# A change to a kernel

A Trainium2 kernel in Tile for eight cores. Each change is traced through the code before it is run; then its result is given, and at the end why.

## The inputs

From the reference program:

~~~python
kernel_name = 'mk_prb_d1_jaxref_r4_309c20'
def setup_float32(seed: int=0):
    np.random.seed(seed)
    _w = jnp.asarray
    def _L0_attn_setup():
        import jax, jax.numpy as jnp
        import numpy as np
        B, T, C = (8, 256, 512)
        def wkv(time_decay, time_first, k, v):
            w = -jnp.exp(time_decay)
            u = time_first
            b, t, c = k.shape
            k_t = jnp.transpose(k, (1, 0, 2))
            v_t = jnp.transpose(v, (1, 0, 2))
            def step(carry, kv):
                p, q, o = carry
                kt, vt = kv
                no = jnp.maximum(o, u + kt)
                A = jnp.exp(o - no)
                Bc = jnp.exp(u + kt - no)
                y = (A * p + Bc * vt) / (A * q + Bc)
                no2 = jnp.maximum(w + o, kt)
                A2 = jnp.exp(w + o - no2)
                B2 = jnp.exp(kt - no2)
                return ((A2 * p + B2 * vt, A2 * q + B2, no2), y)
            init = (jnp.zeros((b, c), k.dtype), jnp.zeros((b, c), k.dtype), jnp.full((b, c), -1e+38, k.dtype))
            _, y = jax.lax.scan(step, init, (k_t, v_t))
            return jnp.transpose(y, (1, 0, 2))
        key = jax.random.key(0)
        k1, k2, k3, k4, k5 = jax.random.split(key, 5)
        x = jax.random.normal(k1, (B, T, C), dtype=jnp.float32)
        W_rvk = jax.random.normal(k2, (3 * C, C), dtype=jnp.float32) / np.sqrt(C).astype(np.float32)
        W_out = jax.random.normal(k3, (C, C), dtype=jnp.float32) / np.sqrt(C).astype(np.float32)
        time_decay = jax.random.normal(k4, (C,), dtype=jnp.float32) * 0.1
        time_first = jax.random.normal(k5, (C,), dtype=jnp.float32) * 0.1
        return {'x': x, 'W_rvk': W_rvk, 'W_out': W_out, 'time_decay': time_decay, 'time_first': time_first}
    _L0_attn_in = _L0_attn_setup()
    def _L0_ffn_setup():
        import jax, jax.numpy as jnp
        import numpy as np
        B, S, H = (2, 512, 512)
        INTER = 256
        N_ROUTED = 8
        ZERO = 4
        TOTAL = N_ROUTED + ZERO
        TOP_K = 2
        SCALE = 1.5
        key = jax.random.key(0)
        k0, k1, k2, k3, k4, k5 = jax.random.split(key, 6)
        w = 0.02
        return {'hidden_states': jax.random.normal(k0, (B, S, H), jnp.float32), 'classifier_w': jax.random.normal(k1, (TOTAL, H), jnp.float32) * w, 'e_score_correction_bias': jax.random.normal(k2, (TOTAL,), jnp.float32) * w, 'gate_w': jax.random.normal(k3, (N_ROUTED, INTER, H), jnp.float32) * w, 'up_w': jax.random.normal(k4, (N_ROUTED, INTER, H), jnp.float32) * w, 'down_w': jax.random.normal(k5, (N_ROUTED, H, INTER), jnp.float32) * w}
    _L0_ffn_in = _L0_ffn_setup()
    _d = {'L0_attn_x': _L0_attn_in['x'], 'L0_attn_W_rvk': _L0_attn_in['W_rvk'], 'L0_attn_W_out': _L0_attn_in['W_out'], 'L0_attn_time_decay': _L0_attn_in['time_decay'], 'L0_attn_time_first': _L0_attn_in['time_first'], 'L0_ffn_classifier_w': _L0_ffn_in['classifier_w'], 'L0_ffn_e_score_correction_bias': _L0_ffn_in['e_score_correction_bias'], 'L0_ffn_gate_w': _L0_ffn_in['gate_w'], 'L0_ffn_up_w': _L0_ffn_in['up_w'], 'L0_ffn_down_w': _L0_ffn_in['down_w']}
    _x0 = _d['L0_attn_x']
    _d['L0_attn_x'] = jax.random.normal(jax.random.fold_in(jax.random.key(0), 1), (1, 2048, 512), dtype=_x0.dtype)
    del _x0
    return _d
def setup_inputs():
    return {k: jnp.asarray(v).astype(jnp.bfloat16) for k, v in setup_float32(0).items()}
~~~

## The kernel

This version passes the check below.

~~~python
from concourse import mybir
import concourse.bass as bass
from concourse.kernels.custom_comms.operand import get_peer_info
from concourse.libnrt import PhysicalAddress
from concourse.masks import make_identity
from concourse.replica_groups import logical_to_physical_core_id
AX = ("core_a", "core_b", "hbm")
ACT = mybir.ActivationFunctionType
ALU = mybir.AluOpType
ENG = mybir.EngineType
X = mybir.AxisListType.X
BF = mybir.dt.bfloat16
F32 = mybir.dt.float32
NEG = -1e38
T = 256
NE = 8
def input_shard_spec():
    return {"L0_attn_x": (None, AX, None)}
def kernel(tc, ins, outs):
    nc = tc.nc
    with (
        tc.sbuf_pool(name="c", bufs=1) as cp,
        tc.sbuf_pool(name="wk", bufs=3) as wk,
        tc.psum_pool(name="po", bufs=1) as po,
        tc.psum_pool(name="pg", bufs=2) as pg,
        tc.psum_pool(name="pm", bufs=2) as pm,
    ):
        with tc.manual_schedule(engines={ENG.PE, ENG.Activation, ENG.DVE}):
            body(tc, nc, ins, outs, cp, wk, po, pg, pm)
def body(tc, nc, ins, outs, cp, wk, po, pg, pm):
    V, S, G, PE = nc.vector, nc.scalar, nc.gpsimd, nc.tensor
    out = outs[0]
    x = ins["L0_attn_x"]
    w_rvk, w_out = ins["L0_attn_W_rvk"], ins["L0_attn_W_out"]
    gw, uw, dw = ins["L0_ffn_gate_w"], ins["L0_ffn_up_w"], ins["L0_ffn_down_w"]
    cw, eb = ins["L0_ffn_classifier_w"], ins["L0_ffn_e_score_correction_bias"]
    td, tf = ins["L0_attn_time_decay"], ins["L0_attn_time_first"]
    xr = x[0].rearrange("(a p) d -> p a d", p=128)
    xs = [cp.tile([128, 512], BF, name=f"xs{a}") for a in range(2)]
    nc.sync.dma_start(out=xs[0][:], in_=xr[:, 0, :])
    S.dma_start(out=xs[1][:], in_=xr[:, 1, :])
    small = cp.tile([12, 512], BF, name="small")
    tdf = cp.tile([8, 128], BF, name="tdf")
    S.dma_start(out=tdf[0:4, :], in_=td[:].rearrange("(a p) -> a p", p=128))
    S.dma_start(out=tdf[4:8, :], in_=tf[:].rearrange("(a p) -> a p", p=128))
    S.dma_start(out=small[:], in_=cw[:, :])
    ebb = cp.tile([128, 12], BF, name="ebb")
    S.dma_start(out=ebb[:], in_=eb[:].unsqueeze(0).to_broadcast([128, 12]))
    S.preload_act_table(ACT.Exp)
    wpr = [cp.tile([128, 4, 512], BF, name=f"wpr{i}") for i in range(3)]
    wo = cp.tile([128, 4, 512], BF, name="wo")
    for i in (2, 1, 0):
        nc.sync.dma_start_transpose(wpr[i][:], w_rvk[i * 512 : (i + 1) * 512, :])
    gt = [cp.tile([128, 4, 512], BF, name=f"gt{e}") for e in range(NE // 2)]
    ut = [cp.tile([128, 4, 512], BF, name=f"ut{e}") for e in range(NE // 2)]
    dt_ = [cp.tile([128, 2, 1024], BF, name=f"dt{e}") for e in range(NE // 2)]
    def load_g(e):
        nc.sync.dma_start_transpose(gt[e][:], gw[2 * e : 2 * e + 2].rearrange("e i h -> (e i) h"))
    def load_u(e):
        nc.sync.dma_start_transpose(ut[e][:], uw[2 * e : 2 * e + 2].rearrange("e i h -> (e i) h"))
    def load_d(e):
        nc.sync.dma_start_transpose(dt_[e][:], dw[2 * e : 2 * e + 2].rearrange("e h i -> (e h) i"))
    load_g(0)
    load_u(0)
    load_d(0)
    ident = cp.tile([128, 128], BF, name="ident")
    junk = cp.tile([128, 512], BF, name="junk")
    V.memset(junk[:], 1.0)
    make_identity(nc, ident[:])
    eps = cp.tile([128, 2], F32, name="eps")
    G.memset(eps[:], -0.5)
    revt = cp.tile([128, T], F32, name="revt")
    G.iota(revt[:], pattern=[[-1, T]], base=T - 1, channel_multiplier=0, allow_small_or_imprecise_dtypes=True)
    fwdt = cp.tile([128, T], F32, name="fwdt")
    G.iota(fwdt[:], pattern=[[1, T]], base=1, channel_multiplier=0, allow_small_or_imprecise_dtypes=True)
    iota12 = cp.tile([128, 12], F32, name="iota12")
    G.iota(iota12[:], pattern=[[1, 12]], base=0, channel_multiplier=0, allow_small_or_imprecise_dtypes=True)
    for i in range(9):
        pj = pm.tile([128, 512], F32, name="pt")
        PE.matmul(pj[:], junk[:, 0:128], junk[:], start=True, stop=True)
    st = cp.tile([128, 2, 6], F32, name="st")
    mv = [cp.tile([128, 2], F32, name=f"mv{a}") for a in range(2)]
    rstd = [cp.tile([128, 1], F32, name=f"rstd{a}") for a in range(2)]
    vare = [cp.tile([128, 1], F32, name=f"vare{a}") for a in range(2)]
    xn = [cp.tile([128, 512], BF, name=f"xn{a}") for a in range(2)]
    for a in range(2):
        V.bn_stats(out=st[:, a, :], in_=xs[a][:])
        V.bn_aggr(out=mv[a][:], in_=st[:, a, :])
        V.tensor_scalar_add(vare[a][:], mv[a][:, 1:2], 1e-5)
        G.tensor_tensor(out=rstd[a][:], in0=vare[a][:], in1=eps[:, 0:1], op=ALU.pow)
    pt = pm.tile([128, 4, 256], BF, name="pt")
    PE.transpose(pt[:, 0, 16:24], tdf[0:8, :], ident[0:8, 0:8])
    for c in range(4):
        PE.transpose(pt[:, c, 0:12], small[0:12, c * 128 : (c + 1) * 128], ident[0:12, 0:12])
    tdt = cp.tile([128, 8], F32, name="tdt")
    cwt = cp.tile([128, 4, 12], BF, name="cwt")
    V.tensor_copy(tdt[:], pt[:, 0, 16:24])
    V.tensor_scalar(out=xn[0][:], in0=xs[0][:], scalar1=mv[0][:, 0:1], scalar2=rstd[0][:], op0=ALU.subtract, op1=ALU.mult)
    V.tensor_copy(cwt[:], pt[:, :, 0:12])
    V.tensor_scalar(out=xn[1][:], in0=xs[1][:], scalar1=mv[1][:, 0:1], scalar2=rstd[1][:], op0=ALU.subtract, op1=ALU.mult)
    wdec = cp.tile([128, 4], F32, name="wdec")
    nwdec = cp.tile([128, 4], F32, name="nwdec")
    hu = cp.tile([128, 4], F32, name="hu")
    S.activation(nwdec[:], tdt[:, 0:4], ACT.Exp)
    S.mul(wdec[:], nwdec[:], -1.0)
    G.tensor_tensor(out=hu[:], in0=nwdec[:], in1=tdt[:, 4:8], op=ALU.subtract)
    G.tensor_scalar_mul(hu[:], hu[:], 0.5)
    dk = cp.tile([128, 4, T], F32, name="dk")
    dkf = cp.tile([128, 4, T], F32, name="dkf")
    tab = cp.tile([128, 3, 16], F32, name="tab")
    mytab = cp.tile([128, 3, 8], F32, name="mytab")
    G.memset(tab[:], 0.0)
    G.iota(tab[:, 0, 0:7], pattern=[[-T, 7]], base=6 * T, channel_multiplier=0, allow_small_or_imprecise_dtypes=True)
    G.memset(tab[:, 1, 0:7], 1.0)
    G.memset(tab[:, 2, 7:16], NEG)
    pid = G.partition_id()
    G.tensor_copy(mytab[:], tab[:, :, bass.ds(7 - pid, 8)])
    xnt = cp.tile([128, 4, T], BF, name="xnt")
    pts = [pm.tile([128, 4, 256], BF, name="pt") for _ in range(2)]
    for a in range(2):
        for c in range(4):
            PE.transpose(pts[c // 2][:, c % 2, a * 128 : (a + 1) * 128], xn[a][:, c * 128 : (c + 1) * 128], ident[:])
    S.activation(dk[:, 0, :], revt[:], ACT.Copy, scale=wdec[:, 0:1])
    V.tensor_copy(xnt[:, 0:2, :], pts[0][:, 0:2, :])
    S.copy(xnt[:, 2:4, :], pts[1][:, 0:2, :])
    ksb = cp.tile([128, 4, T], F32, name="ksb")
    vsb = cp.tile([128, 4, T], BF, name="vsb")
    thr = cp.tile([128, 4, T], BF, name="thr")
    def proj(i, h):
        ps = pg.tile([128, 2, T], F32, name="gu"[h])
        for j in range(2):
            d0 = (2 * h + j) * 128
            for c in range(4):
                PE.matmul(ps[:, j, :], wpr[i][:, c, d0 : d0 + 128], xnt[:, c, :], start=(c == 0), stop=(c == 3))
        return ps
    for c in range(1, 4):
        S.activation(dk[:, c, :], revt[:], ACT.Copy, scale=wdec[:, c : c + 1])
    for h in range(2):
        ps = proj(2, h)
        S.copy(ksb[:, 2 * h : 2 * h + 2, :], ps[:])
    lg = pm.tile([128, 4, 128], F32, name="pt")
    for a in range(2):
        for c in range(4):
            PE.matmul(lg[:, a, 0:12], xnt[:, c, a * 128 : (a + 1) * 128], cwt[:, c, :], start=(c == 0), stop=(c == 3))
    for h in range(2):
        ps = proj(1, h)
        S.copy(vsb[:, 2 * h : 2 * h + 2, :], ps[:])
    summ = cp.tile([128, 3, 4], F32, name="summ")
    nego = cp.tile([128, 4], F32, name="nego")
    kd = cp.tile([128, 4, T], F32, name="kd")
    ke = cp.tile([128, 4, T], F32, name="ke")
    scr = cp.tile([128, T], F32, name="scr")
    for c in range(4):
        V.tensor_tensor_reduce(out=kd[:, c, :], in0=ksb[:, c, :], in1=dk[:, c, :], scale=1.0, scalar=NEG, op0=ALU.add, op1=ALU.max, accum_out=summ[:, 0, c : c + 1])
        if c % 2:
            V.tensor_scalar_mul(nego[:, c - 1 : c + 1], summ[:, 0, c - 1 : c + 1], -1.0)
    for c in range(4):
        S.activation(ke[:, c, :], kd[:, c, :], ACT.Exp, bias=nego[:, c : c + 1], accum_out=summ[:, 1, c : c + 1])
    mx = cp.tile([128, 2], F32, name="mx")
    pr = cp.tile([128, 2, 12], F32, name="pr")
    sm = cp.tile([128, 2], F32, name="sm")
    bi = cp.tile([128, 2, 12], F32, name="bi")
    m8 = cp.tile([128, 2, 8], F32, name="m8")
    i8 = cp.tile([128, 2, 8], mybir.dt.uint32, name="i8")
    i8f = cp.tile([128, 2, 8], F32, name="i8f")
    wt = cp.tile([128, 2, 12], F32, name="wt")
    wt2 = cp.tile([128, 2, 12], F32, name="wt2")
    wtb = cp.tile([128, 2, 8], BF, name="wtb")
    wz = cp.tile([128, 2], F32, name="wz")
    V.tensor_reduce(out=mx[:], in_=lg[:, 0:2, 0:12], axis=X, op=ALU.max, negate=True)
    for a in range(2):
        S.activation(pr[:, a, :], lg[:, a, 0:12], ACT.Exp, bias=mx[:, a : a + 1], accum_out=sm[:, a : a + 1])
    for c in range(4):
        V.tensor_tensor_reduce(out=scr[:], in0=ke[:, c, :], in1=vsb[:, c, :], scale=1.0, scalar=0.0, op0=ALU.mult, op1=ALU.add, accum_out=summ[:, 2, c : c + 1])
    allsum = cp.tile([128, 8, 12], F32, name="allsum")
    with tc.collective(replica_groups=[list(range(8))], shared_outs=[allsum[:]], sems=1) as cc:
        (recv,) = cc.sems
        cc.remote_dma_broadcast_einops(allsum[:], summ[:].rearrange("p a b -> p (a b)"), remote_sem=recv, repeat="R p f -> S p R f")
        cc.wait_inc(recv, 16, acquire=[allsum[:]])
    for e in range(1, NE // 2):
        load_g(e)
        load_u(e)
        load_d(e)
        if e == 2:
            nc.sync.dma_start_transpose(wo[:], w_out[:, :])
    kw = cp.tile([128, 4, T], F32, name="kw")
    for c in range(4):
        S.activation(kw[:, c, :], ksb[:, c, :], ACT.Identity, bias=nwdec[:, c : c + 1])
    for h in range(2):
        ps = proj(0, h)
        S.activation(thr[:, 2 * h : 2 * h + 2, :], ps[:], ACT.Tanh, scale=0.5)
    for c in range(4):
        S.activation(dkf[:, c, :], fwdt[:], ACT.Copy, scale=wdec[:, c : c + 1])
    V.reciprocal(sm[:], sm[:])
    for a in range(2):
        V.tensor_scalar_mul(pr[:, a, :], pr[:, a, :], sm[:, a : a + 1])
    V.tensor_add(bi[:], pr[:], ebb[:].unsqueeze(1).to_broadcast([128, 2, 12]))
    for a in range(2):
        V.max(out=m8[:, a, :], in_=bi[:, a, :])
    for a in range(2):
        V.max_index(out=i8[:, a, :], in_max=m8[:, a, :], in_values=bi[:, a, :])
    V.tensor_scalar_mul(pr[:], pr[:], 1.5)
    V.tensor_copy(i8f[:], i8[:])
    for a in range(2):
        V.scalar_tensor_tensor(out=wt[:, a, :], in0=iota12[:], scalar=i8f[:, a, 0:1], in1=pr[:, a, :], op0=ALU.is_equal, op1=ALU.mult)
        V.scalar_tensor_tensor(out=wt2[:, a, :], in0=iota12[:], scalar=i8f[:, a, 1:2], in1=pr[:, a, :], op0=ALU.is_equal, op1=ALU.mult)
    V.tensor_add(wt[:], wt[:], wt2[:])
    V.tensor_copy(wtb[:], wt[:, :, 0:8])
    V.tensor_reduce(out=wz[:], in_=wt[:, :, 8:12], axis=X, op=ALU.add)
    wbc = cp.tile([128, NE, T], BF, name="wbc")
    def bcast(e2):
        pb = pm.tile([128, 2, T], F32, name="pt")
        for j in range(2):
            for a in range(2):
                PE.matmul(pb[:, j, a * 128 : (a + 1) * 128], wtb[:, a, 2 * e2 + j : 2 * e2 + j + 1].to_broadcast([128, 128]), ident[:], start=True, stop=True)
        S.copy(wbc[:, 2 * e2 : 2 * e2 + 2, :], pb[:])
    oloc = cp.tile([128, 4, T + 1], F32, name="oloc")
    mloc = cp.tile([128, 4, T], F32, name="mloc")
    mc = cp.tile([128, 4, T], F32, name="mc")
    G.memset(oloc[:, :, 0], NEG)
    G.tensor_tensor(out=mc[:], in0=dkf[:], in1=ksb[:], op=ALU.subtract)
    for c in range(4):
        V.tensor_tensor_scan(out=oloc[:, c, 1:], data0=wdec[:, c : c + 1].to_broadcast([128, T]), data1=ksb[:, c, :], initial=NEG, op0=ALU.add, op1=ALU.max)
    G.tensor_tensor(out=mloc[:], in0=oloc[:, :, 0:T], in1=kw[:], op=ALU.subtract)
    acc = [po.tile([128, 512], F32, name=f"acc{a}") for a in range(2)]
    def gate_up(e, t0=0, n=T):
        pgt = pg.tile([128, 2, T], F32, name="g")
        put = pg.tile([128, 2, T], F32, name="u")
        for w, ps in ((gt[e // 2], pgt), (ut[e // 2], put)):
            for j in range(2):
                i0 = (e % 2) * 256 + j * 128
                for c in range(4):
                    PE.matmul(ps[:, j, 0:n], w[:, c, i0 : i0 + 128], xnt[:, c, t0 : t0 + n], start=(c == 0), stop=(c == 3))
        return e, pgt, put, t0, n
    def act_silu(e, pgt, put, t0, n, last=None):
        s = wk.tile([128, 2, T], BF, name="s")
        h = wk.tile([128, 2, T], BF, name="h")
        S.activation(s[:, :, 0:n], pgt[:, :, 0:n], ACT.Silu)
        V.tensor_mul(h[:, :, 0:n], put[:, :, 0:n], s[:, :, 0:n])
        if last is None and e < 2:
            return e, h, t0, n
        return weigh(e, h, t0, n, last)
    def weigh(e, h, t0, n, last=None):
        ac = wk.tile([128, 2, T], BF, name="ac")
        (last or G).tensor_tensor(out=ac[:, :, 0:n], in0=h[:, :, 0:n], in1=wbc[:, e, t0 : t0 + n].unsqueeze(1).to_broadcast([128, 2, n]), op=ALU.mult)
        return e, ac, t0, n
    def act_tanh(e, pgt, put, t0, n):
        th = wk.tile([128, 2, T], BF, name="th")
        ub = wk.tile([128, 2, T], BF, name="ub")
        h = wk.tile([128, 2, T], BF, name="h")
        ac = wk.tile([128, 2, T], BF, name="ac")
        S.activation(th[:], pgt[:], ACT.Tanh, scale=0.5)
        S.activation(ub[:], put[:], ACT.Copy, scale=0.5)
        V.scalar_tensor_tensor(out=h[:], in0=th[:], scalar=1.0, in1=pgt[:], op0=ALU.add, op1=ALU.mult)
        G.tensor_tensor(out=ub[:], in0=ub[:], in1=wbc[:, e, :].unsqueeze(1).to_broadcast([128, 2, T]), op=ALU.mult)
        V.tensor_mul(ac[:], h[:], ub[:])
        return e, ac, t0, n
    def outs_of(a):
        return [(acc[0], 0, 512)] if a == 0 else [(acc[1], 0, 256), (acc1b[0], 256, 512)]
    acc1b = []
    def down(e, ac, t0, n, a, stop=False):
        for ps, c0, c1 in outs_of(a):
            for j in range(2):
                o = a * 128 - t0
                PE.matmul(ps[:, 0 : c1 - c0], ac[:, j, o : o + 128], dt_[e // 2][:, j, (e % 2) * 512 + c0 : (e % 2) * 512 + c1], start=(e == 0 and j == 0), stop=stop and j == 1)
    def down2(x):
        down(*x, 0)
        down(*x, 1)
    g0 = gate_up(0)
    h0 = act_silu(*g0)
    g1 = gate_up(1)
    bcast(0)
    a0 = weigh(*h0)
    h1 = act_silu(*g1)
    a1 = weigh(*h1)
    for i in range(1, 4):
        bcast(i)
    acc1b.append(pm.tile([128, 512], F32, name="pt"))
    S.preload_act_table(ACT.Exp)
    wd = cp.tile([128, 4, 8], F32, name="wd")
    for c in range(4):
        V.scalar_tensor_tensor(out=wd[:, c, :], in0=mytab[:, 0, :], scalar=wdec[:, c : c + 1], in1=mytab[:, 2, :], op0=ALU.mult, op1=ALU.add)
    asv = allsum[:].rearrange("p r (a c) -> p a c r", a=3)
    oc = cp.tile([128, 4, 8], F32, name="oc")
    O = cp.tile([128, 4], F32, name="O")
    ec = cp.tile([128, 4, 8], F32, name="ec")
    qc = cp.tile([128, 4, 8], F32, name="qc")
    qc2 = cp.tile([128, 4, 8], F32, name="qc2")
    P0 = cp.tile([128, 4], F32, name="P0")
    Q0 = cp.tile([128, 4], F32, name="Q0")
    pfull = cp.tile([128, 4, T + 1], BF, name="pfull")
    qfull = cp.tile([128, 4, T + 1], BF, name="qfull")
    m = cp.tile([128, 4, T], F32, name="m")
    a2 = cp.tile([128, 4, T], BF, name="a2")
    b2 = cp.tile([128, 4, T], BF, name="b2")
    bv = cp.tile([128, 4, T], BF, name="bv")
    sg = cp.tile([128, 4, T], BF, name="sg")
    t1 = cp.tile([128, 4, T], BF, name="t1")
    t2 = cp.tile([128, 4, T], F32, name="t2")
    t3 = cp.tile([128, 4, T], BF, name="t3")
    r1 = cp.tile([128, 4, T], F32, name="r1")
    r2 = cp.tile([128, 4, T], F32, name="r2")
    yt = cp.tile([128, 4, T], BF, name="yt")
    res = cp.tile([128, 2, 512], F32, name="res")
    V.tensor_add(oc[:], asv[:, 0], wd[:])
    V.tensor_reduce(out=O[:], in_=oc[:], axis=X, op=ALU.max)
    V.tensor_sub(oc[:], oc[:], O[:].unsqueeze(2).to_broadcast([128, 4, 8]))
    S.activation(ec[:], oc[:], ACT.Exp)
    def decays(h):
        hs = slice(2 * h, 2 * h + 2)
        for c in (2 * h, 2 * h + 1):
            V.scalar_tensor_tensor(out=m[:, c, :], in0=mc[:, c, :], scalar=O[:, c : c + 1], in1=mloc[:, c, :], op0=ALU.add, op1=ALU.max)
        S.activation(r1[:, hs, :], m[:, hs, :], ACT.Relu)
        S.activation(r2[:, hs, :], m[:, hs, :], ACT.Relu, scale=-1.0)
        S.activation(b2[:, hs, :], r1[:, hs, :], ACT.Exp, scale=-1.0)
        S.activation(a2[:, hs, :], r2[:, hs, :], ACT.Exp, scale=-1.0)
        G.tensor_tensor(out=bv[:, hs, :], in0=b2[:, hs, :], in1=vsb[:, hs, :], op=ALU.mult)
    def gate(c):
        S.activation(sg[:, c, :], m[:, c, :], ACT.Tanh, bias=hu[:, c : c + 1], scale=0.5)
    def scan(c):
        V.tensor_tensor_scan(out=qfull[:, c, 1:], data0=a2[:, c, :], data1=b2[:, c, :], initial=Q0[:, c : c + 1], op0=ALU.mult, op1=ALU.add)
        V.tensor_tensor_scan(out=pfull[:, c, 1:], data0=a2[:, c, :], data1=bv[:, c, :], initial=P0[:, c : c + 1], op0=ALU.mult, op1=ALU.add)
        G.tensor_tensor(out=t1[:, c, :], in0=pfull[:, c, 0:T], in1=vsb[:, c, :], op=ALU.subtract)
    def mix(c):
        V.tensor_scalar(out=sg[:, c, :], in0=sg[:, c, :], scalar1=0.5, scalar2=0.5, op0=ALU.mult, op1=ALU.add)
        V.scalar_tensor_tensor(out=t2[:, c, :], in0=qfull[:, c, 0:T], scalar=-1.0, in1=sg[:, c, :], op0=ALU.add, op1=ALU.mult)
        V.tensor_mul(t1[:, c, :], t1[:, c, :], sg[:, c, :])
        V.tensor_add(t1[:, c, :], t1[:, c, :], vsb[:, c, :])
        G.tensor_tensor(out=t3[:, c, :], in0=t1[:, c, :], in1=thr[:, c, :], op=ALU.mult)
    decays(0)
    V.tensor_mul(ec[:], ec[:], mytab[:, 1, :].unsqueeze(1).to_broadcast([128, 4, 8]))
    V.tensor_mul(qc[:], ec[:], asv[:, 1])
    V.tensor_mul(qc2[:], ec[:], asv[:, 2])
    V.tensor_reduce(out=Q0[:], in_=qc[:], axis=X, op=ALU.add)
    V.tensor_reduce(out=P0[:], in_=qc2[:], axis=X, op=ALU.add)
    V.tensor_copy(qfull[:, :, 0], Q0[:])
    V.tensor_copy(pfull[:, :, 0], P0[:])
    V.tensor_scalar(out=thr[:], in0=thr[:], scalar1=0.5, scalar2=0.5, op0=ALU.mult, op1=ALU.add)
    gate(0)
    gate(1)
    scan(0)
    g2 = gate_up(2)
    down2(a0)
    down2(a1)
    a2_ = act_tanh(*g2)
    decays(1)
    scan(1)
    mix(0)
    gate(2)
    gate(3)
    g3 = gate_up(3)
    down2(a2_)
    a3_ = act_tanh(*g3)
    scan(2)
    mix(1)
    g4 = gate_up(4)
    down2(a3_)
    a4_ = act_tanh(*g4)
    scan(3)
    mix(2)
    mix(3)
    S.activation(t2[:], t2[:], ACT.Ln, bias=1.0)
    S.activation(t2[:], t2[:], ACT.Exp, scale=-1.0)
    g5 = gate_up(5)
    down2(a4_)
    a5_ = act_silu(*g5)
    V.tensor_mul(yt[:], t3[:], t2[:])
    for a in range(2):
        V.scalar_tensor_tensor(out=res[:, a, :], in0=xn[a][:], scalar=wz[:, a : a + 1], in1=xs[a][:], op0=ALU.mult, op1=ALU.add)
    def wout(a):
        for ps, c0, c1 in outs_of(a):
            for c in range(4):
                PE.matmul(ps[:, 0 : c1 - c0], yt[:, c, a * 128 : (a + 1) * 128], wo[:, c, c0:c1], start=False, stop=False)
    of = [cp.tile([128, 512], BF, name=f"of{a}") for a in range(2)]
    g60 = gate_up(6, 0, 128)
    a60 = act_silu(*g60)
    down2(a5_)
    g70 = gate_up(7, 0, 128)
    a70 = act_silu(*g70, last=V)
    wout(0)
    down(*a60, 0)
    g61 = gate_up(6, 128, 128)
    a61 = act_silu(*g61)
    down(*a70, 0, stop=True)
    V.tensor_add(of[0][:], acc[0][:], res[:, 0, :])
    g71 = gate_up(7, 128, 128)
    a71 = act_silu(*g71, last=V)
    wout(1)
    down(*a61, 1)
    down(*a71, 1, stop=True)
    for ps, c0, c1 in outs_of(1):
        V.tensor_add(of[1][:, c0:c1], ps[:, 0 : c1 - c0], res[:, 1, c0:c1])
    pieces = ((0, 0, 512), (1, 0, 256), (1, 256, 512))
    every = [cp.tile([128, 8, c1 - c0], BF, name=f"every{i}") for i, (_, c0, c1) in enumerate(pieces)]
    outv = out[0].rearrange("(r a p) d -> a p r d", r=8, a=2)
    with tc.collective(replica_groups=[list(range(8))], shared_outs=[t[:] for t in every], sems=3) as cc:
        for arm in tc.SwitchCoreId([ENG.Pool, ENG.SP], n=128):
            rank = arm.logical % 8
            base = arm.logical - rank
            def place(r):
                return PhysicalAddress.from_phys(logical_to_physical_core_id(base + r, arm.node_id_4))
            to = get_peer_info(arm.pa, place(0))
            total = sum(bin(get_peer_info(place(r), place(0)).peer_dma_mask).count("1") for r in range(8))
            for i, (a, c0, c1) in enumerate(pieces):
                cc.remote_dma(
                    every[i][:, rank, :],
                    of[a][:, c0:c1],
                    remote_sem=cc.sems[i],
                    pid=to.peer_pid,
                    routing_id=to.peer_routing_id,
                    dma_engine_mask=to.peer_dma_mask,
                )
                if rank == 0:
                    cc.wait_inc(cc.sems[i], total, acquire=[every[i][:]])
                    nc.sync.dma_start(out=outv[a, :, :, c0:c1], in_=every[i][:])
~~~

## The check

Each version is built for the chip and then run in the instruction-level simulator with its race detector on. The run must end, and the outputs must be finite and agree with the reference within bounds. A version can fail by a data race, a semaphore race, a deadlock, NaN or inf, wrong values, a read of memory that it has not written, or a refusal by the build. The simulator fills memory that was never written with NaN and refuses most reads of bytes that still belong to an earlier tile. Tile gives a tile its slot at its first write; tiles of one tag take their slots in the order in which the code first writes them, while other ready work may be reordered; a deadlock over slots is found when the kernel is built.

## Change 1, to the kernel above

~~~diff
--- before.py
+++ after.py
@@ -37,38 +37,43 @@
     td, tf = ins["L0_attn_time_decay"], ins["L0_attn_time_first"]
     xr = x[0].rearrange("(a p) d -> p a d", p=128)
     xs = [cp.tile([128, 512], BF, name=f"xs{a}") for a in range(2)]
-    nc.sync.dma_start(out=xs[0][:], in_=xr[:, 0, :])
-    S.dma_start(out=xs[1][:], in_=xr[:, 1, :])
     small = cp.tile([12, 512], BF, name="small")
     tdf = cp.tile([8, 128], BF, name="tdf")
+    ebb = cp.tile([128, 12], BF, name="ebb")
+    nc.sync.dma_start(out=xs[0][:], in_=xr[:, 0, :])
+    nc.sync.dma_start(out=xs[1][:], in_=xr[:, 1, :])
     S.dma_start(out=tdf[0:4, :], in_=td[:].rearrange("(a p) -> a p", p=128))
     S.dma_start(out=tdf[4:8, :], in_=tf[:].rearrange("(a p) -> a p", p=128))
+    S.preload_act_table(ACT.Exp)
     S.dma_start(out=small[:], in_=cw[:, :])
-    ebb = cp.tile([128, 12], BF, name="ebb")
     S.dma_start(out=ebb[:], in_=eb[:].unsqueeze(0).to_broadcast([128, 12]))
-    S.preload_act_table(ACT.Exp)
-    wpr = [cp.tile([128, 4, 512], BF, name=f"wpr{i}") for i in range(3)]
+    wvk = cp.tile([128, 4, 1024], BF, name="wvk")
+    wr = cp.tile([128, 4, 512], BF, name="wr")
+    wpr = [(wr, 0), (wvk, 0), (wvk, 512)]
+    won = cp.tile([128, 4, 512], BF, name="won")
     wo = cp.tile([128, 4, 512], BF, name="wo")
-    for i in (2, 1, 0):
-        nc.sync.dma_start_transpose(wpr[i][:], w_rvk[i * 512 : (i + 1) * 512, :])
+    nc.sync.dma_start_transpose(wvk[:], w_rvk[512:1536, :])
+    nc.sync.dma_start_transpose(wr[:], w_rvk[0:512, :])
     gt = [cp.tile([128, 4, 512], BF, name=f"gt{e}") for e in range(NE // 2)]
     ut = [cp.tile([128, 4, 512], BF, name=f"ut{e}") for e in range(NE // 2)]
-    dt_ = [cp.tile([128, 2, 1024], BF, name=f"dt{e}") for e in range(NE // 2)]
+    d01 = cp.tile([128, 2, 2048], BF, name="d01")
+    d23 = [cp.tile([128, 2, 1024], BF, name=f"d{e}") for e in (2, 3)]
     def load_g(e):
         nc.sync.dma_start_transpose(gt[e][:], gw[2 * e : 2 * e + 2].rearrange("e i h -> (e i) h"))
     def load_u(e):
         nc.sync.dma_start_transpose(ut[e][:], uw[2 * e : 2 * e + 2].rearrange("e i h -> (e i) h"))
-    def load_d(e):
-        nc.sync.dma_start_transpose(dt_[e][:], dw[2 * e : 2 * e + 2].rearrange("e h i -> (e h) i"))
+    def load_d(t, e0, e1):
+        nc.sync.dma_start_transpose(t[:], dw[e0:e1].rearrange("e h i -> (e h) i"))
+    def dcols(e, j, c0, c1):
+        t, e0 = (d01, 0) if e < 4 else (d23[e // 2 - 2], e // 2 * 2)
+        return t[:, j, (e - e0) * 512 + c0 : (e - e0) * 512 + c1]
     load_g(0)
     load_u(0)
-    load_d(0)
+    nc.sync.dma_start(out=won[:], in_=w_out[:, :].rearrange("(a p) c -> p a c", p=128))
     ident = cp.tile([128, 128], BF, name="ident")
     junk = cp.tile([128, 512], BF, name="junk")
     V.memset(junk[:], 1.0)
     make_identity(nc, ident[:])
-    eps = cp.tile([128, 2], F32, name="eps")
-    G.memset(eps[:], -0.5)
     revt = cp.tile([128, T], F32, name="revt")
     G.iota(revt[:], pattern=[[-1, T]], base=T - 1, channel_multiplier=0, allow_small_or_imprecise_dtypes=True)
     fwdt = cp.tile([128, T], F32, name="fwdt")
@@ -81,19 +86,17 @@
     st = cp.tile([128, 2, 6], F32, name="st")
     mv = [cp.tile([128, 2], F32, name=f"mv{a}") for a in range(2)]
     rstd = [cp.tile([128, 1], F32, name=f"rstd{a}") for a in range(2)]
-    vare = [cp.tile([128, 1], F32, name=f"vare{a}") for a in range(2)]
     xn = [cp.tile([128, 512], BF, name=f"xn{a}") for a in range(2)]
+    tdt = cp.tile([128, 8], F32, name="tdt")
+    cwt = cp.tile([128, 4, 12], BF, name="cwt")
+    pt = pm.tile([128, 4, 256], BF, name="pt")
+    PE.transpose(pt[:, 0, 16:24], tdf[0:8, :], ident[0:8, 0:8])
+    for c in range(4):
+        PE.transpose(pt[:, c, 0:12], small[0:12, c * 128 : (c + 1) * 128], ident[0:12, 0:12])
     for a in range(2):
         V.bn_stats(out=st[:, a, :], in_=xs[a][:])
         V.bn_aggr(out=mv[a][:], in_=st[:, a, :])
-        V.tensor_scalar_add(vare[a][:], mv[a][:, 1:2], 1e-5)
-        G.tensor_tensor(out=rstd[a][:], in0=vare[a][:], in1=eps[:, 0:1], op=ALU.pow)
-    pt = pm.tile([128, 4, 256], BF, name="pt")
-    PE.transpose(pt[:, 0, 16:24], tdf[0:8, :], ident[0:8, 0:8])
-    for c in range(4):
-        PE.transpose(pt[:, c, 0:12], small[0:12, c * 128 : (c + 1) * 128], ident[0:12, 0:12])
-    tdt = cp.tile([128, 8], F32, name="tdt")
-    cwt = cp.tile([128, 4, 12], BF, name="cwt")
+        G.tensor_scalar(out=rstd[a][:], in0=mv[a][:, 1:2], scalar1=1e-5, scalar2=-0.5, op0=ALU.add, op1=ALU.pow)
     V.tensor_copy(tdt[:], pt[:, 0, 16:24])
     V.tensor_scalar(out=xn[0][:], in0=xs[0][:], scalar1=mv[0][:, 0:1], scalar2=rstd[0][:], op0=ALU.subtract, op1=ALU.mult)
     V.tensor_copy(cwt[:], pt[:, :, 0:12])
@@ -101,61 +104,51 @@
     wdec = cp.tile([128, 4], F32, name="wdec")
     nwdec = cp.tile([128, 4], F32, name="nwdec")
     hu = cp.tile([128, 4], F32, name="hu")
+    dk = cp.tile([128, 4, T], F32, name="dk")
+    dkf = cp.tile([128, 4, T], F32, name="dkf")
     S.activation(nwdec[:], tdt[:, 0:4], ACT.Exp)
     S.mul(wdec[:], nwdec[:], -1.0)
+    for c in range(4):
+        S.activation(dk[:, c, :], revt[:], ACT.Copy, scale=wdec[:, c : c + 1])
     G.tensor_tensor(out=hu[:], in0=nwdec[:], in1=tdt[:, 4:8], op=ALU.subtract)
     G.tensor_scalar_mul(hu[:], hu[:], 0.5)
-    dk = cp.tile([128, 4, T], F32, name="dk")
-    dkf = cp.tile([128, 4, T], F32, name="dkf")
     tab = cp.tile([128, 3, 16], F32, name="tab")
     mytab = cp.tile([128, 3, 8], F32, name="mytab")
+    wd = cp.tile([128, 4, 8], F32, name="wd")
     G.memset(tab[:], 0.0)
     G.iota(tab[:, 0, 0:7], pattern=[[-T, 7]], base=6 * T, channel_multiplier=0, allow_small_or_imprecise_dtypes=True)
     G.memset(tab[:, 1, 0:7], 1.0)
     G.memset(tab[:, 2, 7:16], NEG)
     pid = G.partition_id()
     G.tensor_copy(mytab[:], tab[:, :, bass.ds(7 - pid, 8)])
+    for c in range(4):
+        G.tensor_scalar_mul(dkf[:, c, :], fwdt[:], wdec[:, c : c + 1])
     xnt = cp.tile([128, 4, T], BF, name="xnt")
     pts = [pm.tile([128, 4, 256], BF, name="pt") for _ in range(2)]
     for a in range(2):
         for c in range(4):
             PE.transpose(pts[c // 2][:, c % 2, a * 128 : (a + 1) * 128], xn[a][:, c * 128 : (c + 1) * 128], ident[:])
-    S.activation(dk[:, 0, :], revt[:], ACT.Copy, scale=wdec[:, 0:1])
     V.tensor_copy(xnt[:, 0:2, :], pts[0][:, 0:2, :])
     S.copy(xnt[:, 2:4, :], pts[1][:, 0:2, :])
+    for c in range(4):
+        V.scalar_tensor_tensor(out=wd[:, c, :], in0=mytab[:, 0, :], scalar=wdec[:, c : c + 1], in1=mytab[:, 2, :], op0=ALU.mult, op1=ALU.add)
     ksb = cp.tile([128, 4, T], F32, name="ksb")
     vsb = cp.tile([128, 4, T], BF, name="vsb")
     thr = cp.tile([128, 4, T], BF, name="thr")
     def proj(i, h):
         ps = pg.tile([128, 2, T], F32, name="gu"[h])
         for j in range(2):
-            d0 = (2 * h + j) * 128
+            w, d0 = wpr[i]
+            d0 += (2 * h + j) * 128
             for c in range(4):
-                PE.matmul(ps[:, j, :], wpr[i][:, c, d0 : d0 + 128], xnt[:, c, :], start=(c == 0), stop=(c == 3))
+                PE.matmul(ps[:, j, :], w[:, c, d0 : d0 + 128], xnt[:, c, :], start=(c == 0), stop=(c == 3))
         return ps
-    for c in range(1, 4):
-        S.activation(dk[:, c, :], revt[:], ACT.Copy, scale=wdec[:, c : c + 1])
-    for h in range(2):
-        ps = proj(2, h)
-        S.copy(ksb[:, 2 * h : 2 * h + 2, :], ps[:])
-    lg = pm.tile([128, 4, 128], F32, name="pt")
-    for a in range(2):
-        for c in range(4):
-            PE.matmul(lg[:, a, 0:12], xnt[:, c, a * 128 : (a + 1) * 128], cwt[:, c, :], start=(c == 0), stop=(c == 3))
-    for h in range(2):
-        ps = proj(1, h)
-        S.copy(vsb[:, 2 * h : 2 * h + 2, :], ps[:])
     summ = cp.tile([128, 3, 4], F32, name="summ")
     nego = cp.tile([128, 4], F32, name="nego")
     kd = cp.tile([128, 4, T], F32, name="kd")
     ke = cp.tile([128, 4, T], F32, name="ke")
     scr = cp.tile([128, T], F32, name="scr")
-    for c in range(4):
-        V.tensor_tensor_reduce(out=kd[:, c, :], in0=ksb[:, c, :], in1=dk[:, c, :], scale=1.0, scalar=NEG, op0=ALU.add, op1=ALU.max, accum_out=summ[:, 0, c : c + 1])
-        if c % 2:
-            V.tensor_scalar_mul(nego[:, c - 1 : c + 1], summ[:, 0, c - 1 : c + 1], -1.0)
-    for c in range(4):
-        S.activation(ke[:, c, :], kd[:, c, :], ACT.Exp, bias=nego[:, c : c + 1], accum_out=summ[:, 1, c : c + 1])
+    mc = cp.tile([128, 4, T], F32, name="mc")
     mx = cp.tile([128, 2], F32, name="mx")
     pr = cp.tile([128, 2, 12], F32, name="pr")
     sm = cp.tile([128, 2], F32, name="sm")
@@ -167,46 +160,69 @@
     wt2 = cp.tile([128, 2, 12], F32, name="wt2")
     wtb = cp.tile([128, 2, 8], BF, name="wtb")
     wz = cp.tile([128, 2], F32, name="wz")
+    for h in range(2):
+        hs = slice(2 * h, 2 * h + 2)
+        ps = proj(2, h)
+        S.copy(ksb[:, hs, :], ps[:])
+        G.tensor_tensor(out=mc[:, hs, :], in0=dkf[:, hs, :], in1=ksb[:, hs, :], op=ALU.subtract)
+        for c in (2 * h, 2 * h + 1):
+            V.tensor_tensor_reduce(out=kd[:, c, :], in0=ksb[:, c, :], in1=dk[:, c, :], scale=1.0, scalar=NEG, op0=ALU.add, op1=ALU.max, accum_out=summ[:, 0, c : c + 1])
+        V.tensor_scalar_mul(nego[:, hs], summ[:, 0, hs], -1.0)
+    for c in range(4):
+        S.activation(ke[:, c, :], kd[:, c, :], ACT.Exp, bias=nego[:, c : c + 1], accum_out=summ[:, 1, c : c + 1])
+    lg = pm.tile([128, 4, 128], F32, name="pt")
+    for a in range(2):
+        for c in range(4):
+            PE.matmul(lg[:, a, 0:12], xnt[:, c, a * 128 : (a + 1) * 128], cwt[:, c, :], start=(c == 0), stop=(c == 3))
     V.tensor_reduce(out=mx[:], in_=lg[:, 0:2, 0:12], axis=X, op=ALU.max, negate=True)
     for a in range(2):
         S.activation(pr[:, a, :], lg[:, a, 0:12], ACT.Exp, bias=mx[:, a : a + 1], accum_out=sm[:, a : a + 1])
-    for c in range(4):
-        V.tensor_tensor_reduce(out=scr[:], in0=ke[:, c, :], in1=vsb[:, c, :], scale=1.0, scalar=0.0, op0=ALU.mult, op1=ALU.add, accum_out=summ[:, 2, c : c + 1])
+    for h in range(2):
+        ps = proj(1, h)
+        V.tensor_copy(vsb[:, 2 * h : 2 * h + 2, :], ps[:])
+        for c in (2 * h, 2 * h + 1):
+            V.tensor_tensor_reduce(out=scr[:], in0=ke[:, c, :], in1=vsb[:, c, :], scale=1.0, scalar=0.0, op0=ALU.mult, op1=ALU.add, accum_out=summ[:, 2, c : c + 1])
     allsum = cp.tile([128, 8, 12], F32, name="allsum")
     with tc.collective(replica_groups=[list(range(8))], shared_outs=[allsum[:]], sems=1) as cc:
         (recv,) = cc.sems
         cc.remote_dma_broadcast_einops(allsum[:], summ[:].rearrange("p a b -> p (a b)"), remote_sem=recv, repeat="R p f -> S p R f")
         cc.wait_inc(recv, 16, acquire=[allsum[:]])
-    for e in range(1, NE // 2):
+    load_g(1)
+    load_u(1)
+    load_d(d01, 0, 4)
+    for e in (2, 3):
         load_g(e)
         load_u(e)
-        load_d(e)
-        if e == 2:
-            nc.sync.dma_start_transpose(wo[:], w_out[:, :])
-    kw = cp.tile([128, 4, T], F32, name="kw")
-    for c in range(4):
-        S.activation(kw[:, c, :], ksb[:, c, :], ACT.Identity, bias=nwdec[:, c : c + 1])
+        load_d(d23[e - 2], 2 * e, 2 * e + 2)
     for h in range(2):
         ps = proj(0, h)
         S.activation(thr[:, 2 * h : 2 * h + 2, :], ps[:], ACT.Tanh, scale=0.5)
-    for c in range(4):
-        S.activation(dkf[:, c, :], fwdt[:], ACT.Copy, scale=wdec[:, c : c + 1])
-    V.reciprocal(sm[:], sm[:])
-    for a in range(2):
-        V.tensor_scalar_mul(pr[:, a, :], pr[:, a, :], sm[:, a : a + 1])
-    V.tensor_add(bi[:], pr[:], ebb[:].unsqueeze(1).to_broadcast([128, 2, 12]))
-    for a in range(2):
-        V.max(out=m8[:, a, :], in_=bi[:, a, :])
-    for a in range(2):
-        V.max_index(out=i8[:, a, :], in_max=m8[:, a, :], in_values=bi[:, a, :])
-    V.tensor_scalar_mul(pr[:], pr[:], 1.5)
-    V.tensor_copy(i8f[:], i8[:])
-    for a in range(2):
-        V.scalar_tensor_tensor(out=wt[:, a, :], in0=iota12[:], scalar=i8f[:, a, 0:1], in1=pr[:, a, :], op0=ALU.is_equal, op1=ALU.mult)
-        V.scalar_tensor_tensor(out=wt2[:, a, :], in0=iota12[:], scalar=i8f[:, a, 1:2], in1=pr[:, a, :], op0=ALU.is_equal, op1=ALU.mult)
-    V.tensor_add(wt[:], wt[:], wt2[:])
-    V.tensor_copy(wtb[:], wt[:, :, 0:8])
-    V.tensor_reduce(out=wz[:], in_=wt[:, :, 8:12], axis=X, op=ALU.add)
+    G.tensor_scalar(out=thr[:], in0=thr[:], scalar1=0.5, scalar2=0.5, op0=ALU.mult, op1=ALU.add)
+    nloc = cp.tile([128, 4, T + 1], F32, name="nloc")
+    mloc = cp.tile([128, 4, T], F32, name="mloc")
+    G.memset(nloc[:, :, 0], NEG)
+    for h in range(2):
+        hs = slice(2 * h, 2 * h + 2)
+        for c in (2 * h, 2 * h + 1):
+            V.tensor_tensor_scan(out=nloc[:, c, 1:], data0=ksb[:, c, :], data1=wdec[:, c : c + 1].to_broadcast([128, T]), initial=NEG, op0=ALU.max, op1=ALU.add)
+        G.tensor_tensor(out=mloc[:, hs, :], in0=nloc[:, hs, 0:T], in1=ksb[:, hs, :], op=ALU.subtract)
+    def route():
+        V.reciprocal(sm[:], sm[:])
+        for a in range(2):
+            V.tensor_scalar_mul(pr[:, a, :], pr[:, a, :], sm[:, a : a + 1])
+        V.tensor_add(bi[:], pr[:], ebb[:].unsqueeze(1).to_broadcast([128, 2, 12]))
+        for a in range(2):
+            V.max(out=m8[:, a, :], in_=bi[:, a, :])
+        for a in range(2):
+            V.max_index(out=i8[:, a, :], in_max=m8[:, a, :], in_values=bi[:, a, :])
+        V.tensor_scalar_mul(pr[:], pr[:], 1.5)
+        V.tensor_copy(i8f[:], i8[:])
+        for a in range(2):
+            V.scalar_tensor_tensor(out=wt[:, a, :], in0=iota12[:], scalar=i8f[:, a, 0:1], in1=pr[:, a, :], op0=ALU.is_equal, op1=ALU.mult)
+            V.scalar_tensor_tensor(out=wt2[:, a, :], in0=iota12[:], scalar=i8f[:, a, 1:2], in1=pr[:, a, :], op0=ALU.is_equal, op1=ALU.mult)
+        V.tensor_add(wt[:], wt[:], wt2[:])
+        V.tensor_copy(wtb[:], wt[:, :, 0:8])
+        V.tensor_reduce(out=wz[:], in_=wt[:, :, 8:12], axis=X, op=ALU.add)
     wbc = cp.tile([128, NE, T], BF, name="wbc")
     def bcast(e2):
         pb = pm.tile([128, 2, T], F32, name="pt")
@@ -214,14 +230,6 @@
             for a in range(2):
                 PE.matmul(pb[:, j, a * 128 : (a + 1) * 128], wtb[:, a, 2 * e2 + j : 2 * e2 + j + 1].to_broadcast([128, 128]), ident[:], start=True, stop=True)
         S.copy(wbc[:, 2 * e2 : 2 * e2 + 2, :], pb[:])
-    oloc = cp.tile([128, 4, T + 1], F32, name="oloc")
-    mloc = cp.tile([128, 4, T], F32, name="mloc")
-    mc = cp.tile([128, 4, T], F32, name="mc")
-    G.memset(oloc[:, :, 0], NEG)
-    G.tensor_tensor(out=mc[:], in0=dkf[:], in1=ksb[:], op=ALU.subtract)
-    for c in range(4):
-        V.tensor_tensor_scan(out=oloc[:, c, 1:], data0=wdec[:, c : c + 1].to_broadcast([128, T]), data1=ksb[:, c, :], initial=NEG, op0=ALU.add, op1=ALU.max)
-    G.tensor_tensor(out=mloc[:], in0=oloc[:, :, 0:T], in1=kw[:], op=ALU.subtract)
     acc = [po.tile([128, 512], F32, name=f"acc{a}") for a in range(2)]
     def gate_up(e, t0=0, n=T):
         pgt = pg.tile([128, 2, T], F32, name="g")
@@ -237,24 +245,20 @@
         h = wk.tile([128, 2, T], BF, name="h")
         S.activation(s[:, :, 0:n], pgt[:, :, 0:n], ACT.Silu)
         V.tensor_mul(h[:, :, 0:n], put[:, :, 0:n], s[:, :, 0:n])
-        if last is None and e < 2:
-            return e, h, t0, n
         return weigh(e, h, t0, n, last)
     def weigh(e, h, t0, n, last=None):
-        ac = wk.tile([128, 2, T], BF, name="ac")
+        ac = wk.tile([128, 2, T], BF, name="ac", bufs=6)
         (last or G).tensor_tensor(out=ac[:, :, 0:n], in0=h[:, :, 0:n], in1=wbc[:, e, t0 : t0 + n].unsqueeze(1).to_broadcast([128, 2, n]), op=ALU.mult)
         return e, ac, t0, n
     def act_tanh(e, pgt, put, t0, n):
         th = wk.tile([128, 2, T], BF, name="th")
         ub = wk.tile([128, 2, T], BF, name="ub")
         h = wk.tile([128, 2, T], BF, name="h")
-        ac = wk.tile([128, 2, T], BF, name="ac")
         S.activation(th[:], pgt[:], ACT.Tanh, scale=0.5)
         S.activation(ub[:], put[:], ACT.Copy, scale=0.5)
         V.scalar_tensor_tensor(out=h[:], in0=th[:], scalar=1.0, in1=pgt[:], op0=ALU.add, op1=ALU.mult)
-        G.tensor_tensor(out=ub[:], in0=ub[:], in1=wbc[:, e, :].unsqueeze(1).to_broadcast([128, 2, T]), op=ALU.mult)
-        V.tensor_mul(ac[:], h[:], ub[:])
-        return e, ac, t0, n
+        V.tensor_mul(h[:], h[:], ub[:])
+        return e, h, t0, n
     def outs_of(a):
         return [(acc[0], 0, 512)] if a == 0 else [(acc[1], 0, 256), (acc1b[0], 256, 512)]
     acc1b = []
@@ -262,24 +266,13 @@
         for ps, c0, c1 in outs_of(a):
             for j in range(2):
                 o = a * 128 - t0
-                PE.matmul(ps[:, 0 : c1 - c0], ac[:, j, o : o + 128], dt_[e // 2][:, j, (e % 2) * 512 + c0 : (e % 2) * 512 + c1], start=(e == 0 and j == 0), stop=stop and j == 1)
+                PE.matmul(ps[:, 0 : c1 - c0], ac[:, j, o : o + 128], dcols(e, j, c0, c1), start=(e == 0 and j == 0), stop=stop and j == 1)
     def down2(x):
         down(*x, 0)
         down(*x, 1)
     g0 = gate_up(0)
-    h0 = act_silu(*g0)
+    h0 = act_tanh(*g0)
     g1 = gate_up(1)
-    bcast(0)
-    a0 = weigh(*h0)
-    h1 = act_silu(*g1)
-    a1 = weigh(*h1)
-    for i in range(1, 4):
-        bcast(i)
-    acc1b.append(pm.tile([128, 512], F32, name="pt"))
-    S.preload_act_table(ACT.Exp)
-    wd = cp.tile([128, 4, 8], F32, name="wd")
-    for c in range(4):
-        V.scalar_tensor_tensor(out=wd[:, c, :], in0=mytab[:, 0, :], scalar=wdec[:, c : c + 1], in1=mytab[:, 2, :], op0=ALU.mult, op1=ALU.add)
     asv = allsum[:].rearrange("p r (a c) -> p a c r", a=3)
     oc = cp.tile([128, 4, 8], F32, name="oc")
     O = cp.tile([128, 4], F32, name="O")
@@ -302,10 +295,6 @@
     r2 = cp.tile([128, 4, T], F32, name="r2")
     yt = cp.tile([128, 4, T], BF, name="yt")
     res = cp.tile([128, 2, 512], F32, name="res")
-    V.tensor_add(oc[:], asv[:, 0], wd[:])
-    V.tensor_reduce(out=O[:], in_=oc[:], axis=X, op=ALU.max)
-    V.tensor_sub(oc[:], oc[:], O[:].unsqueeze(2).to_broadcast([128, 4, 8]))
-    S.activation(ec[:], oc[:], ACT.Exp)
     def decays(h):
         hs = slice(2 * h, 2 * h + 2)
         for c in (2 * h, 2 * h + 1):
@@ -327,7 +316,12 @@
         V.tensor_mul(t1[:, c, :], t1[:, c, :], sg[:, c, :])
         V.tensor_add(t1[:, c, :], t1[:, c, :], vsb[:, c, :])
         G.tensor_tensor(out=t3[:, c, :], in0=t1[:, c, :], in1=thr[:, c, :], op=ALU.mult)
+    V.tensor_add(oc[:], asv[:, 0], wd[:])
+    V.tensor_reduce(out=O[:], in_=oc[:], axis=X, op=ALU.max)
+    V.tensor_sub(oc[:], oc[:], O[:].unsqueeze(2).to_broadcast([128, 4, 8]))
+    S.activation(ec[:], oc[:], ACT.Exp)
     decays(0)
+    h1 = act_tanh(*g1)
     V.tensor_mul(ec[:], ec[:], mytab[:, 1, :].unsqueeze(1).to_broadcast([128, 4, 8]))
     V.tensor_mul(qc[:], ec[:], asv[:, 1])
     V.tensor_mul(qc2[:], ec[:], asv[:, 2])
@@ -335,52 +329,64 @@
     V.tensor_reduce(out=P0[:], in_=qc2[:], axis=X, op=ALU.add)
     V.tensor_copy(qfull[:, :, 0], Q0[:])
     V.tensor_copy(pfull[:, :, 0], P0[:])
-    V.tensor_scalar(out=thr[:], in0=thr[:], scalar1=0.5, scalar2=0.5, op0=ALU.mult, op1=ALU.add)
+    pw = [pm.tile([128, 2, 512], BF, name="pt") for _ in range(2)]
+    for c in range(4):
+        for a in range(4):
+            PE.transpose(pw[c // 2][:, c % 2, a * 128 : (a + 1) * 128], won[:, a, c * 128 : (c + 1) * 128], ident[:])
+    decays(1)
+    route()
+    for h in range(2):
+        S.copy(wo[:, 2 * h : 2 * h + 2, :], pw[h][:])
+    S.preload_act_table(ACT.Silu)
     gate(0)
     gate(1)
     scan(0)
     g2 = gate_up(2)
-    down2(a0)
-    down2(a1)
-    a2_ = act_tanh(*g2)
-    decays(1)
+    for i in range(4):
+        bcast(i)
+    acc1b.append(pm.tile([128, 512], F32, name="pt"))
+    a0 = weigh(*h0)
+    a1 = weigh(*h1)
+    a2_ = act_silu(*g2)
     scan(1)
     mix(0)
     gate(2)
     gate(3)
     g3 = gate_up(3)
-    down2(a2_)
-    a3_ = act_tanh(*g3)
+    down2(a0)
+    down2(a1)
+    a3_ = act_silu(*g3)
     scan(2)
     mix(1)
     g4 = gate_up(4)
+    down2(a2_)
+    scan(3)
+    a4_ = act_silu(*g4)
+    mix(2)
+    g5 = gate_up(5)
     down2(a3_)
-    a4_ = act_tanh(*g4)
-    scan(3)
-    mix(2)
     mix(3)
-    S.activation(t2[:], t2[:], ACT.Ln, bias=1.0)
-    S.activation(t2[:], t2[:], ACT.Exp, scale=-1.0)
-    g5 = gate_up(5)
-    down2(a4_)
     a5_ = act_silu(*g5)
-    V.tensor_mul(yt[:], t3[:], t2[:])
+    S.activation(t2[:], t2[:], ACT.Reciprocal, bias=1.0)
+    S.preload_act_table(ACT.Silu)
     for a in range(2):
         V.scalar_tensor_tensor(out=res[:, a, :], in0=xn[a][:], scalar=wz[:, a : a + 1], in1=xs[a][:], op0=ALU.mult, op1=ALU.add)
+    V.tensor_mul(yt[:], t3[:], t2[:])
     def wout(a):
         for ps, c0, c1 in outs_of(a):
             for c in range(4):
                 PE.matmul(ps[:, 0 : c1 - c0], yt[:, c, a * 128 : (a + 1) * 128], wo[:, c, c0:c1], start=False, stop=False)
     of = [cp.tile([128, 512], BF, name=f"of{a}") for a in range(2)]
     g60 = gate_up(6, 0, 128)
+    down2(a4_)
     a60 = act_silu(*g60)
+    g70 = gate_up(7, 0, 128)
     down2(a5_)
-    g70 = gate_up(7, 0, 128)
     a70 = act_silu(*g70, last=V)
+    g61 = gate_up(6, 128, 128)
     wout(0)
+    a61 = act_silu(*g61)
     down(*a60, 0)
-    g61 = gate_up(6, 128, 128)
-    a61 = act_silu(*g61)
     down(*a70, 0, stop=True)
     V.tensor_add(of[0][:], acc[0][:], res[:, 0, :])
     g71 = gate_up(7, 128, 128)
~~~

### Trace

1. Hunks in order.
 - Loads: `xs[1]` moves to sync. `wvk` and `wr` replace three `wpr` tiles; `won` is a plain load of w_out. `d01` and `d23` replace `dt_`. `eps` and `vare` go.
 - `rstd` becomes one G `tensor_scalar`. The first `pt` transposes move ahead of the statistics.
 - `dk` is grouped on S, `dkf` moves to G, `wd` moves early on V.
 - `ksb`, `mc`, `kd` and `nego` go by halves. `lg` follows `proj(2, ...)`. `vsb` is copied by V.
 - `thr` is finished on G. `nloc` replaces `oloc` and `kw`. The routing becomes `route()`.
 - `ac` gets `bufs=6`; `act_tanh` returns unweighted `h`; `down` uses `dcols`.
 - Experts 0 and 1 use tanh, the later ones Silu. `wo` comes from PE transposes through `pw` (tag `pt`). `ACT.Reciprocal` replaces Ln and Exp. The tail order shifts.

2. Do the merged weights index correctly? `wvk[p,c,d]` holds w_rvk[512+d, 128c+p]. `wpr[1] = (wvk, 0)` gives rows 512 to 1023 and `wpr[2] = (wvk, 512)` rows 1024 to 1535. `w, d0 = wpr[i]` stands inside the `j` loop, so `d0 +=` restarts each trip: for i=2, h=1, j=1, d0 = 512+384 = 896, ending at 1024. In bounds.

3. `dcols`: e=0 gives d01 columns 0 to 511; e=3 gives 1536 to 2047, the end of the 2048-wide row. e=4 gives `d23[0]` with e0=4; e=7 gives `d23[1]`, e0=6, columns 512 to 1023. `load_d(d23[e - 2], 2 * e, 2 * e + 2)` fills experts 4-5 and 6-7. All eight are written before `down` reads them.

4. Does the PE path reproduce `wo`? Formerly wo[p,c,d] = w_out[d,128c+p]. Now won[i,a,x] = w_out[128a+i,x], and the transpose puts won[i,a,128c+q] at pw[c//2][q, c%2, 128a+i]. The copy `wo[:, 2 * h : 2 * h + 2, :]` from `pw[h]` restores c = 2h + c%2. Same values. `pw` is [128,2,512] bf16, 2048 bytes, one bank; each output is a 128-wide unit-step run, the form in which the Trainium skill's PSUM page says paired 2-byte transposes land correctly.

5. Statistics: `(var + 1e-5) ** -0.5` is the former value. Operands are SBUF [128,1] fp32 and two immediates, so G touches no PSUM. `dkf` on G reads `fwdt` and a [128,1] scalar, both SBUF; S writes `wdec` first. The in-place `thr` affine on G has SBUF operands too, and follows both Tanh writes.

6. Is the new scan equal? Old: o_t = max(w+o_{t-1}, k_t), mloc = o_{t-1} - (k_t - w). New: n_t = max(k_t, n_{t-1}) + w, hence n_t = o_t + w. Then `nloc[:, hs, 0:T] - ksb` is o_{t-1} + w - k_t. First element: NEG - k_0, still about -1e38 and finite. A middle trip, t=100, reads n_99 from slot 100. Equal.

7. Gating: `h = (th + 1) * g`, `ub = 0.5 * u`, product = silu(g)*u, and `weigh` multiplies once by `wbc`. `act_silu` now weighs at once, but its first call is for expert 2, after all four `bcast`. No double weight. `act_tanh` returns `(e, h, t0, n)`, matching `weigh(*h0)`.

8. PSUM tag `pt`, two slots: nine junk tiles, `pt`, `pts` pair, `lg`, `pw` pair, four `pb`, `acc1b`. `lg` takes the slot freed by the V copy of `pts[0]`; the `pw` pair waits for the S copy of `pts[1]` and for `mx` and both `pr` reads of `lg`. `bcast(0)` and `bcast(1)` wait for the S copies to `wo`, which precede the `bcast` copies on S. `acc1b` is first written in `down2(a0)`, after g3, and nothing follows under that tag. Total banks: po 2, pg 4, pm 2, so 8.

9. Can the manual orders deadlock? PE: g0, g1, `pw`, g2, bcasts, g3, downs. g2 needs the g0 pair, read by S Tanh and Copy and V before g1 is even traced. bcast needs `wtb` from `route()`, which on V comes after `decays(1)` and before `scan(0)`; nothing there needs g2. S reaches the `wo` copies after `decays(1)`, which needs V's `m`. V's first `allsum` read needs `summ`, whose producers are all earlier on V, S and PE. No cycle appears.

10. Tags `g` and `u`: proj(2), proj(1), proj(0) each take one g and one u, each copied out before the second successor. In the tail, g61 needs g60's slot, freed by S Silu and V `tensor_mul` of a60; V's earlier `yt` needs t2 from S, and S runs Reciprocal before a60's Silu. `mix(3)` precedes both. g71 then needs a70's reads, which stand before it.

11. Tag `h`, three slots: h0, h1, expert 2, then expert 3 needs h0's slot, freed by `weigh(*h0)` on G. That needs `wbc`, copied by S before expert 2's Silu. Tag `ac`, six slots: a0, a1, a2_ to a5_; a60 needs a0's, read by `down2(a0)` on PE behind g3, earlier than g60. The last, a71, needs the slot of a3_, read before g60. Closed.

12. Accumulation: `start` only for e=0, j=0. `down2(a0)` is first in `acc[0]`, `acc[1]` and `acc1b`. wout(0) now follows down2(a5_); `stop` remains on expert 7, last in each group. The bank of `acc1b` is its own, so no second `first_mm` enters it. `lg`'s two groups run one after the other, and the skill's PSUM page says the clear touches bits, not data.

13. V's early `wd` needs `mytab` from G. `mytab` needs only the `tab` fills and `pid`, and G's `rstd` needs earlier V statistics. `summ` is behind `wd` on V, so the remote send cannot precede `mytab` in the dependencies.

14. Space: growth is `ac` +3072 and `won` +4096, against `kw` -4096 and the small tiles. The tile list adds to about 200,000 bytes, against about 208 KiB. About 12 KiB remain.

15. `S.activation(t2[:], t2[:], ACT.Reciprocal, bias=1.0)`: is it accurate and admitted? The Trainium skill's ScalarE page lists Reciprocal as an enum member with known accuracy issues and advises VectorE. The result is multiplied into bf16 `yt`, so a modest error would hide. The argument 1 + (q-1)*sg is the one Ln took, so no new zero arises. Whether the builder refuses this function is not shown in any printed line.

16. Weighing: algebra, layouts, slots and orders all close. The riskiest new access is the `pw` pair and what follows under `pt`; `S.copy(wo[:, 2 * h : 2 * h + 2, :], pw[h][:])`, ahead of the bcast copies on S, closes it. The remaining doubt is Reciprocal, which a builder check could refuse; no other fault is found. The forecast is a pass, with refusal as the main alternative.

Verdict before the run: it passes the check (chance of passing: 66 in 100).

### Result

The version was refused by the build.

~~~text
AssertionError: tensor_scalar on nc.gpsimd: op0=add and op1=pow must each be one of bypass, add, subtract, mult, max, min, is_equal, is_gt, is_ge, is_le, is_lt, the Pool engine's TENSOR_SCALAR op set (neuron-cc: NCC_IXCG966 "Instruction engine check failed (Pool)"; a bit-vector op pair is a Vector-engine-only form there, NCC_IBIR766). not_equal and the bit-vector ops run on nc.vector.tensor_scalar; divide, pow, mod and abs_max on neither engine's tensor_scalar
~~~

## Trying a fix

The build refuses `tensor_scalar on nc.gpsimd: op0=add and op1=pow`: `pow` is outside the Pool engine's TENSOR_SCALAR op set. The only such call is `G.tensor_scalar(out=rstd[a][:], ...)` in the statistics loop. Change 1 wrote it in place of a V add of 1e-5 and a G `tensor_tensor` with `ALU.pow` against `eps`. Step 5 checked its value and memory, not its op. The message also bars pow from `nc.vector.tensor_scalar`, so changing the engine is no cure. The repair can raise var + 1e-5 to -0.5 in the two-tensor form that the earlier version used. That needs `eps` back; the sum can stand in `rstd[a]`, so `vare` stays gone. The other new G `tensor_scalar`, on `thr`, uses mult and add, and `tensor_scalar_mul` uses mult; all are listed.

~~~diff
--- before.py
+++ after.py
@@ -75,4 +75,6 @@
     V.memset(junk[:], 1.0)
     make_identity(nc, ident[:])
+    eps = cp.tile([128, 2], F32, name="eps")
+    G.memset(eps[:], -0.5)
     revt = cp.tile([128, T], F32, name="revt")
     G.iota(revt[:], pattern=[[-1, T]], base=T - 1, channel_multiplier=0, allow_small_or_imprecise_dtypes=True)
@@ -97,5 +99,6 @@
         V.bn_stats(out=st[:, a, :], in_=xs[a][:])
         V.bn_aggr(out=mv[a][:], in_=st[:, a, :])
-        G.tensor_scalar(out=rstd[a][:], in0=mv[a][:, 1:2], scalar1=1e-5, scalar2=-0.5, op0=ALU.add, op1=ALU.pow)
+        V.tensor_scalar_add(rstd[a][:], mv[a][:, 1:2], 1e-5)
+        G.tensor_tensor(out=rstd[a][:], in0=rstd[a][:], in1=eps[:, 0:1], op=ALU.pow)
     V.tensor_copy(tdt[:], pt[:, 0, 16:24])
     V.tensor_scalar(out=xn[0][:], in0=xs[0][:], scalar1=mv[0][:, 0:1], scalar2=rstd[0][:], op0=ALU.subtract, op1=ALU.mult)
~~~

Both patched calls are forms that the passing version built. The power is taken in place with equal shapes, and V's normalisation waits for it. `eps` adds one small padded tile to about 200,000 bytes, well under about 208 KiB, and no PSUM slot changes. The refusal came early in the code, so a later one may be hidden: `ACT.Reciprocal` on S is the main doubt, with slot order under `pt` and the new tail behind it. Chance of passing: 66 in 100.

The patched version was refused by the build.

~~~text
ValueError: The Reciprocal and the Rsqrt activation functions have known accuracy issues. Switch to `nc.vector.reciprocal()` (with subsequent nc.scalar.activation(Sqrt) if appropriate)
~~~

### A second try, on top of the first

The first fault is gone: the build no longer stops at the Pool `pow`, and a second refusal that it hid now shows. The message bars the Reciprocal and Rsqrt activation functions and points to `nc.vector.reciprocal()`. The one call is `S.activation(t2[:], t2[:], ACT.Reciprocal, bias=1.0)`, which change 1 put in place of the Ln and Exp pair and about which step 15 left doubt; no Rsqrt is used. In `mix`, `t2` becomes (q - 1) * sg, so the bias makes the denominator 1 + (q - 1) * sg. A repair can add that 1 and invert on V, before `V.tensor_mul(yt[:], t3[:], t2[:])`. Bringing back Ln and Exp would also do, but would undo the change's single reciprocal; V follows the message. Sqrt is not needed.

~~~diff
--- before.py
+++ after.py
@@ -371,5 +371,6 @@
     mix(3)
     a5_ = act_silu(*g5)
-    S.activation(t2[:], t2[:], ACT.Reciprocal, bias=1.0)
+    V.tensor_scalar_add(t2[:], t2[:], 1.0)
+    V.reciprocal(t2[:], t2[:])
     S.preload_act_table(ACT.Silu)
     for a in range(2):
~~~

V holds `mix(3)` before the two new calls and `yt` after them, so `t2` is complete, inverted once and then read, with no wait on S. Both forms already build on V, the reciprocal in place on `sm`, and no tile or PSUM slot is added. The denominator stays positive. What remains is a fault these refusals hid: the `pt` slots, the `pw` transposes, or a race in the reordered tail. The trace closes each, which favours a pass. Chance of passing: 80 in 100.

The patched version passed the check.

The run confirms both mends together: neither refusal returns, and the kernel passes with its race detector on; it was not run on a chip. The two patches together cure both refusals. They give up the single Pool instruction for `rstd` and move the reciprocal from S to V. The second `S.preload_act_table(ACT.Silu)` stays, though no other function now runs on S between it and the Silu of `a5_`. The passing run tested these parts only together.

## Why change 1 failed

Two rules decide the case, both enforced while the kernel is built. On `nc.gpsimd`, each op of a `tensor_scalar` must belong to a fixed set, as the first message states. The earlier kernel was protected by an add on V and a `tensor_tensor` power against `eps`.

The second rule bars a Reciprocal activation on accuracy grounds; its message names the function and no operand. The Trainium skill's ScalarE page gives the same advice: take the reciprocal on VectorE. The earlier kernel was protected by an Ln and an Exp activation, which gave 1 / (1 + x) without that function.

On a chip. The build refuses this version, so no program exists and nothing reaches a chip.

The trace in hindsight. Step 5 went wrong. It checked the value, the memory and the shape, and left it assumed that Pool's `tensor_scalar` accepts `pow`. The removed lines gave the clue: `eps` and `vare` fed a `pow` done as a `tensor_tensor`, and no printed line of the passing kernel uses `pow` in a `tensor_scalar`. That was ground for doubt; the exact op set is stated in the message.

Step 15 found the second fault and left it open. The build after the first patch refused `ACT.Reciprocal`, so the doubt was justified; the ScalarE page's advice weighed for a refusal more than the forecast allowed. Step 16's "no other fault is found", with the forecast of a pass, falls with step 5.

Step 10 stands for the changed kernel. In the patched version `yt` no longer waits for a reciprocal on S, since V makes `t2` itself, and `mix(3)` still precedes it. Step 14 gives "about 200,000 bytes" without its sum, but adding up the printed tile shapes gives about that figure.

To carry over. When a change fuses two elementwise steps into one Pool `tensor_scalar`, check each op against that instruction's op set as well as the operands' memory; `pow` being accepted in `tensor_tensor` does not carry over. Where a page advises against an activation function and names another engine for it, expect that a build may refuse it, and look for it behind the first refusal.
